# A change to a kernel

A Trainium2 kernel in Tile. Each change is traced through the code before it is run; then its result is given, and at the end why.

## The inputs

From the reference program:

~~~python
kernel_name = 'mk_perceiver_d4_seqx_r4_0a58b2'
~~~

The reference program's inputs, by name, type and shape:

~~~text
x: float32 [1, 128, 256]
ctx_768: float32 [1, 12544, 192]
mask_BxS2_bf1: bool [1, 12544]
L0_xattn_Wq: float32 [256, 256]
L0_xattn_Wk: float32 [192, 256]
L0_xattn_Wv: float32 [192, 256]
L0_xattn_Wo: float32 [256, 256]
L0_attn_W_qkv: float32 [768, 256]
L0_attn_b_qkv: float32 [768]
L0_attn_W_out: float32 [256, 256]
L0_attn_b_out: float32 [256]
L0_attn_W_gate: float32 [256, 256]
L0_attn_b_gate: float32 [256]
L0_attn_scale_gain: float32 [11, 16]
L0_attn_W_qscale: float32 [11, 16]
L0_attn_identity_bypass: float32 [16]
L0_ffn_gate_w: float32 [8, 256]
L0_ffn_w_gate: float32 [8, 1024, 256]
L0_ffn_w_up: float32 [8, 1024, 256]
L0_ffn_w_down: float32 [8, 256, 1024]
L1_xattn_Wq: float32 [256, 256]
L1_xattn_bq: float32 [256]
L1_xattn_Wk: float32 [192, 256]
L1_xattn_bk: float32 [256]
L1_xattn_Wv: float32 [192, 256]
L1_xattn_bv: float32 [256]
L1_xattn_Wo: float32 [256, 256]
L1_xattn_bo: float32 [256]
L1_attn_w_qkv: float32 [256, 768]
L1_attn_wo: float32 [256, 256]
L1_attn_lambda_q1: float32 [16]
L1_attn_lambda_q2: float32 [16]
L1_attn_lambda_k1: float32 [16]
L1_attn_lambda_k2: float32 [16]
L1_attn_norm_w: float32 [16, 16]
L1_ffn_router_w: float32 [8, 256]
L1_ffn_w1: float32 [8, 1024, 256]
L1_ffn_b1: float32 [8, 1024]
L1_ffn_w2: float32 [8, 256, 1024]
L1_ffn_b2: float32 [8, 256]
L2_xattn_Wq: float32 [256, 256]
L2_xattn_bq: float32 [256]
L2_xattn_Wk: float32 [192, 256]
L2_xattn_bk: float32 [256]
L2_xattn_Wv: float32 [192, 256]
L2_xattn_bv: float32 [256]
L2_xattn_Wo: float32 [256, 256]
L2_xattn_bo: float32 [256]
L2_attn_wq: float32 [256, 256]
L2_attn_wk: float32 [256, 256]
L2_attn_wv: float32 [256, 256]
L2_attn_wo: float32 [256, 256]
L2_ffn_Ws: float32 [256, 8]
L2_ffn_bs: float32 [8]
L2_ffn_W1: float32 [8, 256, 1024]
L2_ffn_b1: float32 [8, 1024]
L2_ffn_W2: float32 [8, 1024, 256]
L2_ffn_b2: float32 [8, 256]
L3_xattn_Wq: float32 [256, 1024]
L3_xattn_Wk: float32 [192, 1024]
L3_xattn_Wv: float32 [192, 1024]
L3_xattn_Wo: float32 [1024, 256]
L3_xattn_bo: float32 [256]
L3_xattn_q_down: float32 [256, 32]
L3_xattn_q_up: float32 [32, 1024]
L3_xattn_q_alpha: float32 [1]
L3_xattn_k_down: float32 [192, 32]
L3_xattn_k_up: float32 [32, 1024]
L3_xattn_k_alpha: float32 [1]
L3_xattn_v_down: float32 [192, 32]
L3_xattn_v_up: float32 [32, 1024]
L3_xattn_v_alpha: float32 [1]
L3_xattn_o_down: float32 [1024, 32]
L3_xattn_o_up: float32 [32, 256]
L3_xattn_o_alpha: float32 [1]
L3_xattn_Wk_ipa: float32 [192, 1024]
L3_xattn_Wv_ipa: float32 [192, 1024]
L3_attn_w_q: float32 [16, 64, 256]
L3_attn_w_k: float32 [16, 64, 256]
L3_attn_w_v: float32 [16, 64, 256]
L3_attn_w_o: float32 [1024, 256]
L3_ffn_Wg: float32 [256, 8]
L3_ffn_W1: float32 [8, 256, 1024]
L3_ffn_b1: float32 [8, 1024]
L3_ffn_W2: float32 [8, 1024, 256]
L3_ffn_b2: float32 [8, 256]
L3_ffn_Ws1: float32 [256, 1024]
L3_ffn_bs1: float32 [1024]
L3_ffn_Ws2: float32 [1024, 256]
L3_ffn_bs2: float32 [256]
~~~

## The kernel

This version passes the check below. Parts that the changes do not touch are left out, as marked.

~~~python
import math
from contextlib import ExitStack
import numpy as np
import concourse.bacc as bacc
import concourse.bass as bass
import concourse.tile as tile
from concourse import mybir
# ... lines 8 to 13 stand in the diff
ALU = mybir.AluOpType
AX = mybir.AxisListType
PSUM = bass.MemoryType.PSUM
P = 128
D = 256
CD = 192
CB = CD - P
H = 16
S2 = 12544
SB = 512
HB = SB // 2
NSB = -(-S2 // SB)
N_IPA = 4
NE = 8
FF = 1024
RANK = 32
# ... lines 30 to 32 left out
CLAMP = 10000.0
NEG = -1.0e30
def bc(ap, axis, n):
    ap = ap.unsqueeze(axis)
    shape = list(ap.shape)
    shape[axis] = n
    return ap.to_broadcast(shape)
class Net:
    def __init__(self, tc, d, ctx):
        self.tc, self.nc, self.d, self.ctx = tc, tc.nc, d, ctx
        pool = lambda name, bufs, **kw: ctx.enter_context(tc.tile_pool(name=name, bufs=bufs, **kw))
        self.cp = pool("const", 1)
        self.wp = pool("weights", 4)
        self.wsp = pool("wsmall", 4)
        self.rowp = pool("rows", 4)
        self.xp = pool("xres", 2)
# ... lines 49 to 65 stand in the diff
        return self.ppr.tile([P, 2, SB], F32, tag="pair", name="pair")
    def tr(self):
        return self.ptr.tile([P, 4, P], F32, tag="tr", name="tr")
    def acc(self):
        return self.pacc.tile([P, 512], F32, tag="acc", name="acc")
    def stat(self, n=H, tag=None):
        return self.sp.tile([P, n], F32, tag=tag or f"st{n}", name=f"st{n}")
    def mm(self, out, pairs):
        n = len(pairs)
        for i, (lhsT, rhs) in enumerate(pairs):
            self.nc.tensor.matmul(out, lhsT, rhs, start=(i == 0), stop=(i == n - 1))
    def evac(self, out, in_):
# ... lines 78 to 80 left out
        else:
            self.nc.scalar.copy(out, in_)
    def tt(self, out, a, b, op):
        self.nc.vector.tensor_tensor(out, a, b, op)
    def stt(self, out, a, s, b, op0, op1, **kw):
        self.nc.vector.scalar_tensor_tensor(out, a, s, b, op0, op1, **kw)
    def ts(self, out, a, s1, s2, op0, op1=None):
        if op1 is None:
            self.nc.vector.tensor_scalar(out, a, s1, None, op0)
        else:
            self.nc.vector.tensor_scalar(out, a, s1, s2, op0, op1)
    def wbig(self, name):
        return self.wp.tile([P, 2048], F32, tag="w", name=name)
    def load_w(self, src, chunks, n, name, rows=P):
# ... lines 95 to 101 left out
    def load_kv(self, src, n, name, pool=None):
        if pool is not None:
            v = pool.tile([P, 2, n], F32, tag=name, name=name, bufs=1)
        else:
            t = self.wsp.tile([P, 520], F32, tag="ws", name=name) if 2 * n <= 520 else self.wbig(name)
            v = t[:, : 2 * n].rearrange("p (k n) -> p k n", k=2)
        self.nc.sync.dma_start(v[:, 0, :], src[:P])
        for i in range(2):
            self.nc.sync.dma_start(v[i * CB : (i + 1) * CB, 1, :], src[P:])
        return v
# ... lines 112 to 115 left out
    def load_row(self, src, n, pool=None):
        t = (pool or self.rowp).tile([1, n], F32, tag=f"row{n}", name=f"row{n}")
        self.nc.sync.dma_start(t, src)
        return t
    def all_rows(self, src, n, name, pool=None):
        t = (pool or self.ap).tile([P, n], F32, tag=f"bc{n}", name=name)
        self.nc.sync.dma_start(t, src.to_broadcast([P, n]))
        return t
    def group_mask(self, n, w, val, name):
        t = self.cp.tile([P, n], F32, tag=name, name=name)
        g = self.nc.gpsimd
        g.memset(t, val)
        g.affine_select(out=t, in_=t, pattern=[[-w, n]], compare_op=ALU.is_ge, fill=0.0, base=0, channel_multiplier=1)
        g.affine_select(out=t, in_=t, pattern=[[w, n]], compare_op=ALU.is_ge, fill=0.0, base=w - 1, channel_multiplier=-1)
        return t
    def constants(self):
        nc, cp = self.nc, self.cp
        self.ident = cp.tile([P, P], F32, tag="ident", name="ident")
# ... lines 134 to 163 stand in the diff
        nc.gpsimd.dma_start(m8, self.d["mask"])
        mf = pool.tile([nr, P], F32, tag="mf", name="mf")
        nc.vector.tensor_copy(mf, m8)
        self.ts(mf, mf, 0.0, None, ALU.is_gt)
        some = self.stat(1)
        nc.vector.tensor_reduce(some[:nr], mf, AX.X, ALU.max)
        t = self.tr()
        nc.tensor.transpose(t[:1, 0, :nr], some[:nr], self.ident[:nr, :nr])
        top = self.stat(1)
        nc.vector.tensor_reduce(top[:1], t[:1, 0, :nr], AX.X, ALU.max)
        p = self.ps()
        self.mm(p[:, :1], [(self.ones[:1, :], top[:1])])
        self.any = self.cp.tile([P, 1], F32, tag="any", name="any")
# ... lines 177 to 184 stand in the diff
        nc.vector.bn_stats(st, x)
        mv = self.sp.tile([P, nc.vector.BN_AGGR_DIM], F32, tag="mv", name="mv")
        nc.vector.bn_aggr(mv, st)
        r = self.stat(1)
        self.ts(r, mv[:, 1:2], 1e-5, None, ALU.add)
        nc.scalar.activation(r, r, AF.Sqrt)
        nc.vector.reciprocal(r, r)
        xn = self.ap.tile([P, D], F32, tag="xn", name="xn")
        self.ts(xn, x, mv[:, 0:1], r, ALU.subtract, ALU.mult)
        return xn
    def transposed(self, src, n, pool=None, tag="xT", bufs=2):
        out = (pool or self.ap).tile([P, n, P], F32, tag=tag, name=tag, bufs=bufs)
        for i in range(0, n, 4):
            k = min(4, n - i)
            t = self.tr()
            for j in range(k):
                self.nc.tensor.transpose(t[:, j, :], src[:, (i + j) * P : (i + j + 1) * P], self.ident)
# ... lines 202 to 205 left out
    def residual(self, x, p):
        y = self.xp.tile([P, D], F32, tag="x", name="x")
        self.tt(y, x, p, ALU.add)
        return y
    def project_out(self, x, o, w, extra=(), pool=None, n=2):
        oT = self.transposed(o, n, pool, "oT")
        p = self.ps()
        self.mm(p[:, :D], [(oT[:, c, :], w[:, c, :]) for c in range(n)] + list(extra))
        return self.residual(x, p[:, :D])
    def softmax(self, out, src, shape):
        nc, (a, b) = self.nc, shape
        m = self.stat(a)
        nc.vector.tensor_reduce(m, src, AX.X, ALU.max)
        self.tt(out, src, bc(m, 2, b), ALU.subtract)
        nc.scalar.activation(out, out, AF.Exp)
        s = self.stat(a)
# ... lines 222 to 227 stand in the diff
            total = self.attend_in(pool, keep, *args)
# ... lines 229 to 286 stand in the diff
                nc.scalar.copy(v[:, c : c + 3 : 2, :, :hd], of)
            else:
                for i, at, m in parts:
                    nc.scalar.copy(v[:m, at, :, :hd], of[:m, i])
        def pieces(b, n, u):
            kT = pool.tile([P, kg, SB], F32, tag="kT", name="kT")
            v = vs[units.index((b, n, u)) % len(vs)]
            todo = [lambda g=g: keys(b, n, u, kT, g) for g in range(0, kg, 2)]
            todo += [lambda c=c: values(b, n, u, v, c) for c in range(2) if n > c * P]
            return (kT, v), todo
        units = [(b, n, u) for b, n in blocks for u in range(nu)]
        steps = [(b, n, u, i) for b, n, u in units for i in range(len(quads[u]))]
        made, todo = {}, []
        made[units[0]], todo = pieces(*units[0])
        for make in todo:
            make()
        todo, state = [], {}
        def scores(s):
            b, n, u, qd = steps[s]
# ... lines 306 to 312 stand in the diff
                p = self.pair()
                for i in range(2):
# ... lines 315 to 334 stand in the diff
                least[u] = neg
        def turned(s):
            b, n, u, qd = steps[s]
            out = []
            for i, e in enumerate(state.pop(s)):
                t = self.tr()
                nch = -(-n // P)
                for c in range(nch):
# ... lines 343 to 349 stand in the diff
                if full < nch:
                    copy(eT[: n - full * P, full, :], t[: n - full * P, full, :])
                out.append(eT)
            state[s] = out
        def weighted(s):
            b, n, u, qd = steps[s]
            _, v = made[b, n, u]
            if qd == 0:
                state[b, u] += (self.acc(),)
            a = state[b, u][3]
            eTs = state.pop(s)
            nch = -(-n // P)
            for first, c in ((first, c) for first in range(0, 4, across) for c in range(nch)):
                kc = min(P, n - c * P)
                for i, eT in list(enumerate(eTs))[first : first + across]:
                    at = 4 // across * qd + i // across
                    r = slice(i % across * width, (i % across + 1) * width)
                    o = a[r, at * P : (at + 1) * P]
                    nc.tensor.matmul(
                        o, v[:kc, c, quads[u][qd][i][3], :], eT[:kc, c, :], start=c == 0, stop=c == nch - 1
                    )
            if qd == len(quads[u]) - 1:
                del made[b, n, u]
                oT = pool.tile([P, hpu // across * P], F32, tag="oT", name="oT", bufs=1)
                self.evac(oT, a[:, : hpu // across * P])
                ready.append((u, oT, *state.pop((b, u))[:3]))
        def fold():
            u, oT, neg, old, sums = ready.pop()
            t = self.tr()
# ... lines 379 to 397 stand in the diff
            if s < n_steps:
                b, n, u, qd = steps[s]
                scores(s)
                if qd == 0:
                    at = units.index((b, n, u)) + 1
                    if at < len(units):
                        made[units[at]], todo = pieces(*units[at])
            if ready:
                fold()
            if 0 <= s - 2 < n_steps:
                weighted(s - 2)
            if s < n_steps:
                left = len(quads[u]) - qd
                for _ in range(-(-len(todo) // left)):
                    todo.pop(0)()
# ... lines 413 to 419 stand in the diff
            r = self.stat(hpu)
            self.nc.vector.reciprocal(r.unsqueeze(2), t[:, :, hd : hd + 1])
            for qd, quad in enumerate(quads[u]):
                first, step = quad[0][3], quad[1][3] - quad[0][3]
# ... lines 424 to 465 stand in the diff
        with self.tc.tile_pool(name=name, bufs=2) as pool:
            xT = self.normed(x)
            wq = self.load_w(d[f"{name}_Wq"], 2, D, "wq")
            bq = self.load_row(d[f"{name}_bq"], D)
            wk = self.load_kv(d[f"{name}_Wk"], D, "wk")
            wv = self.load_kv(d[f"{name}_Wv"], D, "wv")
            bk = self.load_column(d[f"{name}_bk"], pool, "bk")
            bv = self.all_rows(d[f"{name}_bv"], D, "bv", pool)
            wo = self.load_w(d[f"{name}_Wo"], 2, D, "wo")
# ... lines 475 to 505 stand in the diff
        nc.vector.memset(many, float(S2))
        p = self.ps()
        self.mm(p[:, :D], [(xT[:, k, :], wq[:, k, :]) for k in range(2)] + [(self.ones[:1, :], bq)])
        q = pool.tile([P, D], F32, tag="gq", name="gq", bufs=1)
        nc.vector.tensor_copy(q, p[:, :D])
        p = self.ps()
        self.mm(p[:, :D], [(wide[:, k, :], wk[:, k, :]) for k in range(2)] + [(many, bk)])
        self.tt(q, q, p[:, :D], ALU.mult)
        self.tt(q, q, q, ALU.not_equal)
        found = self.stat(1)
        nc.vector.tensor_reduce(found, q, AX.X, ALU.max)
        p = self.ps()
        self.mm(p[:, :1], [(self.ones, found)])
        nc.vector.tensor_copy(found, p[:, :1])
        self.ts(found, found, 0.0, None, ALU.is_gt)
        bad = pool.tile([P, D], F32, tag="bad", name="bad", bufs=1)
        nc.vector.tensor_copy(bad, found.to_broadcast([P, D]))
        p = self.ps()
        self.mm(p[:, :D], [(wide[:, k, :], wv[:, k, :]) for k in range(2)])
        mean = pool.tile([P, D], F32, tag="mean", name="mean", bufs=1)
        self.stt(mean, p[:, :D], 1.0 / S2, bv, ALU.mult, ALU.add)
        return bad, mean
    def l3_xattn(self, x):
        nc, d = self.nc, self.d
        dims = H * 64
        with self.tc.tile_pool(name="x3", bufs=2) as pool:
            xT = self.normed(x)
            qd = self.load_w(d["L3_xattn_q_down"], 2, RANK, "qd")
# ... lines 534 to 539 left out
            low = pool.tile([RANK, P], F32, tag="low", name="low")
            self.ts(low, p[:RANK, :P], rate[:RANK, 0:1], None, ALU.mult)
            qu = self.load_w(d["L3_xattn_q_up"], 1, dims, "qu", rows=RANK)
            wq = self.load_w(d["L3_xattn_Wq"], 2, dims, "wq")
            qz = pool.tile([P, 8, P], F32, tag="qz", name="qz", bufs=1)
# ... lines 545 to 550 left out
            with self.tc.tile_pool(name="ipa", bufs=1) as ipa:
                self.l3_ipa(ipa, o, qz)
            made = []
            for i, k in ((1, "k"), (2, "v")):
# ... lines 555 to 557 left out
                up = self.load_w(d[f"L3_xattn_{k}_up"], 1, dims, "up", rows=RANK)
                w = self.load_kv(d[f"L3_xattn_W{k}"], dims, "w")
                for c in range(2):
                    for n in range(0, dims, 512):
                        p = self.ps()
                        self.mm(p, [(down[:RANK, c * P : (c + 1) * P], up[:, 0, n : n + 512])])
                        part = w[:, c, n : n + 512]
                        self.stt(part, p, rate[:, i : i + 1], part, ALU.mult, ALU.add)
                made.append(w)
            wk, wv = made
            od = self.load_w(d["L3_xattn_o_down"], 8, RANK, "od")
            ou = self.wsp.tile([P, 520], F32, tag="ws", name="ou")
            nc.sync.dma_start(ou[:RANK, :D], d["L3_xattn_o_up"])
            bo = self.load_row(d["L3_xattn_bo"], D)
# ... lines 572 to 580 stand in the diff
                self.mm(p[:RANK, :P], [(od[:, c, :], oT[:, c, :]) for c in range(8)])
                low = last.tile([RANK, P], F32, tag="low", name="low")
                self.ts(low, p[:RANK, :P], rate[:RANK, 3:4], None, ALU.mult)
                p = self.ps()
                self.mm(
                    p[:, :D],
                    [(oT[:, c, :], wo[:, c, :]) for c in range(8)] + [(self.ones[:1, :], bo), (low, ou[:RANK, :D])],
                )
                return self.residual(x, p[:, :D])
    def l3_ipa(self, pool, o, qz):
        nc, d = self.nc, self.d
        dims, n = H * 64, N_IPA
        wk = self.load_kv(d["L3_xattn_Wk_ipa"], dims, "wki")
        wv = self.load_kv(d["L3_xattn_Wv_ipa"], dims, "wvi")
# ... lines 595 to 601 stand in the diff
            self.mm(p[:, g * n : (g + 1) * n], [(wk[rows[k], k, g * P : (g + 1) * P], last[k]) for k in range(2)])
        kT = pool.tile([P, 8 * n], F32, tag="kTi", name="kTi")
        nc.vector.tensor_copy(kT, p[:, : 8 * n])
        e = pool.tile([P, H, n], F32, tag="ei", name="ei")
        for t in range(2):
            p = self.ps()
            s = slice(t * 64, t * 64 + 64)
            for g in range(8):
                self.mm(p[:, g * n : (g + 1) * n], [(qz[s, g, :], kT[s, g * n : (g + 1) * n])])
            self.softmax(e[:, t::2, :], p[:, : 8 * n].rearrange("p (h k) -> p h k", h=8), (8, n))
        t = self.tr()
        nc.tensor.transpose(t[: H * n, 0, :], e.rearrange("p h k -> p (h k)"), self.ident)
        eT = pool.tile([H * n, P], F32, tag="eTi", name="eTi")
        nc.vector.tensor_copy(eT, t[: H * n, 0, :])
        many = pool.tile([P, 2, H, n], F32, tag="many", name="many")
        for k in range(2):
            nc.vector.tensor_copy(many[rows[k], k], bc(last[k], 1, H))
        m4 = self.group_mask(H, n, 1.0, "m4")
        for half in range(2):
# ... lines 621 to 633 left out
    def l0_attn(self, x):
        nc, d = self.nc, self.d
        with self.tc.tile_pool(name="a0", bufs=2) as pool:
            wide = pool.tile([P, 2 * P], F32, tag="wide", name="wide", bufs=1)
# ... lines 638 to 650 left out
            xT = self.normed(x)
# ... lines 652 to 707 left out
    def weights_among(self, pool, qT, kT, ng, hpg, mask, scale, causal=None):
        nc = self.nc
        per = max(1, 4 // hpg)
# ... lines 711 to 751 left out
        with self.tc.tile_pool(name="a1", bufs=2) as pool:
# ... lines 753 to 762 left out
            kT = pool.tile([P, 2, P], F32, tag="kT", name="kT", bufs=1)
# ... lines 764 to 798 left out
        with self.tc.tile_pool(name="a2", bufs=2) as pool:
# ... lines 800 to 828 left out
        with self.tc.tile_pool(name="a3", bufs=2) as pool:
# ... lines 830 to 857 left out
    def routed(self, xT, w, bias=None):
        w = self.load_w(w, 2, NE, "router")
        pairs = [(xT[:, k, :], w[:, k, :]) for k in range(2)]
# ... lines 861 to 873 left out
                wide = pool.tile([P, P], F32, tag="wide", name="wide")
# ... lines 875 to 878 left out
                ahead = pool.tile([P, P], F32, tag="ahead", name="ahead")
# ... lines 880 to 888 left out
        before = pool.tile([P, NE, NE], F32, tag="before", name="before", bufs=1)
# ... lines 890 to 909 left out
    def experts(self, pool, x, xT, jobs):
        nc = self.nc
        sums = [x]
# ... lines 913 to 949 left out
        def output(h, w2, b2, gate):
            p = self.acc()
            pairs = [(h[:, f, :], w2[:, f, :]) for f in range(8)]
# ... lines 953 to 958 left out
        made = None
        for job in jobs:
            now = hidden(job)
            if made is not None:
                output(*made)
            made = now
# ... lines 965 to 970 left out
    def l0_ffn(self, x):
        d = self.d
        with self.tc.tile_pool(name="f0", bufs=2) as pool:
            xT = self.normed(x)
# ... lines 975 to 981 left out
    def l1_ffn(self, x):
        d = self.d
        with self.tc.tile_pool(name="f1", bufs=2) as pool:
            xT = self.normed(x)
# ... lines 986 to 996 left out
    def l2_ffn(self, x):
        d = self.d
        with self.tc.tile_pool(name="f2", bufs=2) as pool:
            xT = self.normed(x)
# ... lines 1001 to 1011 left out
    def l3_ffn(self, x):
        d = self.d
        with self.tc.tile_pool(name="f3", bufs=2) as pool:
            xT = self.normed(x)
# ... lines 1016 to 1025 left out
            jobs.append(("silu", 0.1, d["L3_ffn_Ws1"], None, d["L3_ffn_Ws2"], b1[:, NE * 8 :], d["L3_ffn_bs2"]))
            return self.experts(pool, x, xT, jobs)
    def phases(self):
        return [
            self.l0_xattn, self.l0_attn, self.l0_ffn,
            lambda x: self.xattn_biased(x, "L1_xattn", True), self.l1_attn, self.l1_ffn,
            lambda x: self.xattn_biased(x, "L2_xattn", False), self.l2_attn, self.l2_ffn,
            self.l3_xattn, self.l3_attn, self.l3_ffn,
        ]
    def run(self, out, which=range(12)):
# ... lines 1036 to 1042 stand in the diff
        self.nc.sync.dma_start(out, x)
        self.banks.close()
def layout(inputs):
    a = {k: np.asarray(v) for k, v in inputs.items()}
    given = {"x": a["x"][0], "mask": a["mask_BxS2_bf1"].view(np.uint8).reshape(S2 // P, P)}
    ctx = np.zeros((CD, NSB * SB), np.float32)
    ctx[:, :S2] = a["ctx_768"][0].T
    given["ctxA"] = ctx[:P, :S2]
    given["ctxB"] = ctx[P:].reshape(CB, NSB, 2, HB).transpose(1, 2, 0, 3).reshape(NSB, P, HB)
# ... lines 1052 to 1091 left out
~~~

## The check

Each version is built for the chip and then run in the instruction-level simulator with its race detector on. The run must end, and the outputs must be finite and agree with the reference within bounds. A version can fail by a data race, a semaphore race, a deadlock, NaN or inf, wrong values, a read of memory that it has not written, or a refusal by the build. The simulator fills memory that was never written with NaN and refuses most reads of bytes that still belong to an earlier tile. Tile gives a tile its slot at its first write; tiles of one tag take their slots in the order in which the code first writes them, while other ready work may be reordered; a deadlock over slots is found when the kernel is built.

## Change 1, to the kernel above

~~~diff
--- before.py
+++ after.py
@@ -8,6 +8,7 @@
 from concourse.bass_utils import run_bass_kernel_spmd
 from concourse.masks import make_identity
 F32 = mybir.dt.float32
+BF16 = mybir.dt.bfloat16
 U32 = mybir.dt.uint32
 U8 = mybir.dt.uint8
 AF = mybir.ActivationFunctionType
@@ -49,17 +50,18 @@
         self.ap = pool("act", 2)
         self.sp = pool("stat", 4)
         self.dp = pool("dram", 1, space=bass.MemoryType.DRAM)
-        self.ptr = pool("ptr", 2, space=PSUM)
-        self.pacc = pool("pacc", 2, space=PSUM)
+        self.banks = ExitStack()
         self.singles()
         self.turn = 0
-    def singles(self):
-        self.banks = ExitStack()
-        self.pps = self.banks.enter_context(self.tc.tile_pool(name="pps", bufs=4, space=PSUM))
-    def pairs(self):
+    def psum(self, **pools):
         self.banks.close()
         self.banks = ExitStack()
-        self.ppr = self.banks.enter_context(self.tc.tile_pool(name="ppr", bufs=2, space=PSUM))
+        for name, bufs in pools.items():
+            setattr(self, name, self.banks.enter_context(self.tc.tile_pool(name=name, bufs=bufs, space=PSUM)))
+    def singles(self):
+        self.psum(ptr=2, pacc=2, pps=4)
+    def pairs(self):
+        self.psum(ptr=2, pacc=2, ppr=2)
     def ps(self):
         return self.pps.tile([P, 512], F32, tag="ps", name="ps")
     def pair(self):
@@ -134,30 +136,31 @@
         make_identity(nc, self.ident)
         self.ones = cp.tile([P, P], F32, tag="ones", name="ones")
         nc.gpsimd.memset(self.ones, 1.0)
+        self.ones16 = cp.tile([P, P], BF16, tag="ones16", name="ones16")
+        nc.vector.tensor_copy(self.ones16, self.ones)
         self.m16 = self.group_mask(8, 16, 1.0, "m16")
         self.even = cp.tile([P, 2], F32, tag="even", name="even")
         for s in range(2):
             nc.vector.tensor_reduce(self.even[:, s : s + 1], self.m16[:, s::2], AX.X, ALU.add)
-        self.at16 = cp.tile([P, 1], F32, tag="at16", name="at16")
-        nc.vector.tensor_reduce(self.at16, self.ident.rearrange("p (t e) -> p t e", e=32)[:, :, 16:17], AX.XY, ALU.add)
         self.m64 = self.group_mask(2, 64, 1.0, "m64")
         self.below = cp.tile([P, P], F32, tag="below", name="below")
         nc.gpsimd.affine_select(
             out=self.below, in_=self.ones, pattern=[[-1, P]], compare_op=ALU.is_gt, fill=0.0, base=0, channel_multiplier=1
         )
-    def load_context(self):
+    def context(self, pool, ahead):
         nc, d = self.nc, self.d
-        self.ctxA, self.ctxB = [], []
-        for b in range(NSB):
-            n = min(SB, S2 - b * SB)
-            t = self.cp.tile([P, n], F32, tag=f"ctxA{b}", name=f"ctxA{b}")
-            nc.scalar.dma_start(t, d["ctxA"][:, b * SB : b * SB + n])
-            self.ctxA.append(t)
-            t = self.cp.tile([P, HB], F32, tag=f"ctxB{b}", name=f"ctxB{b}")
-            nc.scalar.dma_start(t, d["ctxB"][b])
-            self.ctxB.append(t)
-        with self.tc.tile_pool(name="mask", bufs=1) as pool:
-            self.load_mask(pool)
+        made = []
+        def get(k, until=None):
+            while len(made) <= k + ahead and (until is None or len(made) < until):
+                b = len(made) % NSB
+                n = min(SB, S2 - b * SB)
+                a = pool.tile([P, SB], F32, tag="ctxA", name="ctxA", bufs=ahead + 2)
+                nc.sync.dma_start(a[:, :n], d["ctxA"][:, b * SB : b * SB + n])
+                c = pool.tile([P, HB], F32, tag="ctxB", name="ctxB", bufs=ahead + 2)
+                nc.sync.dma_start(c, d["ctxB"][b])
+                made.append((a, c))
+            return made[k]
+        return get
     def load_mask(self, pool):
         nc, nr = self.nc, S2 // P
         m8 = pool.tile([nr, P], U8, tag="m8", name="m8")
@@ -177,8 +180,14 @@
         nc.vector.tensor_copy(self.any, p[:, :1])
         self.ts(mf, mf, 1.0, -NEG, ALU.subtract, ALU.mult)
         self.ts(mf, mf, self.any[:nr], None, ALU.mult)
-        self.mask_row = self.dp.tile([nr, P], F32, tag="maskrow", name="maskrow")
-        nc.gpsimd.dma_start(self.mask_row, mf)
+        m16 = pool.tile([nr, P], BF16, tag="m16", name="m16")
+        nc.vector.tensor_copy(m16, mf)
+        self.mask_row = self.dp.tile([nr, P], BF16, tag="maskrow", name="maskrow")
+        nc.gpsimd.dma_start(self.mask_row, m16)
+        t = self.tr()
+        nc.tensor.transpose(t[:, 0, :nr], mf, self.ident[:nr, :nr])
+        self.mask_col = self.cp.tile([P, nr], F32, tag="maskcol", name="maskcol")
+        nc.vector.tensor_copy(self.mask_col, t[:, 0, :nr])
     def layernorm(self, x):
         nc = self.nc
         st = self.sp.tile([P, nc.vector.BN_STATS_DIM], F32, tag="bn", name="bn")
@@ -222,6 +231,165 @@
         nc.vector.tensor_reduce(s, out, AX.X, ALU.add)
         nc.vector.reciprocal(s, s)
         self.tt(out, out, bc(s, 2, b), ALU.mult)
+    def attend_twice(self, keep, o, qz, wk, wv, bias=None, masked=False, clip=None, sums=None):
+        self.psum(px=1, pkv=2)
+        with self.tc.tile_pool(name="twice", bufs=2) as pool:
+            self.attend_twice_in(pool, o, qz, wk, wv, bias, masked, clip, sums)
+        self.singles()
+    def attend_twice_in(self, pool, o, qz, wk, wv, bias, masked, clip, sums):
+        nc = self.nc
+        tiles = [slice(32 * t, 32 * t + 32) for t in range(4)]
+        two = lambda: self.pkv.tile([P, 2, SB], F32, tag="kv", name="kv")
+        x = self.px.tile([P, 4, 2, HB], F32, tag="x", name="scores")
+        kTs = [pool.tile([P, SB], F32, tag=f"kT{b}", name="kT", bufs=1) for b in range(NSB)]
+        vs = [pool.tile([P, 4, 8, 17], F32, tag=f"v{b}", name="v", bufs=1) for b in range(NSB)]
+        for v in vs:
+            nc.gpsimd.memset(v[:, :, :, 16:17], 1.0)
+        wide = pool.tile([P, 2, 4, 32], F32, tag="wide", name="wide", bufs=1)
+        nc.gpsimd.memset(wide, 0.0)
+        rows = None
+        if masked:
+            rows = [pool.tile([P, SB], BF16, tag=f"mask{i}", name="mask", bufs=1) for i in range(3)]
+            for r in rows:
+                nc.gpsimd.memset(r, 0.0)
+        if sums is not None:
+            nc.gpsimd.memset(sums, 0.0)
+        context = self.context(pool, 1)
+        halves = lambda b: [(i, slice(i * CB, i * CB + CB)) for i in range(2) if S2 - b * SB > i * HB]
+        started = {}
+        def project(g, b, first):
+            ctxA, ctxB = context(g * NSB + b, 2 * NSB)
+            cols = slice(g * P, g * P + P)
+            if first:
+                if g == 0 and sums is not None:
+                    n = HB * len(halves(b))
+                    nc.gpsimd.tensor_tensor(sums[:, :n], sums[:, :n], ctxA[:, :n], ALU.add)
+                    nc.gpsimd.tensor_tensor(sums[:, SB:], sums[:, SB:], ctxB, ALU.add)
+                p = started[g, b] = two()
+                for i, r in halves(b):
+                    k = ctxA[:, i * HB : (i + 1) * HB]
+                    nc.tensor.matmul(p[:, i, :HB], wk[:, 0, cols], k, start=True, stop=False, skip_group_check=True)
+                for i, r in halves(b):
+                    for c in range(2):
+                        at = p[:, i, HB + c * P : HB + c * P + P]
+                        k = ctxA[:, i * HB + c * P : i * HB + c * P + P]
+                        nc.tensor.matmul(at, k, wv[:, 0, cols], start=False, stop=False, skip_group_check=True)
+                return
+            p = started.pop((g, b))
+            for i, r in halves(b):
+                nc.tensor.matmul(p[:, i, :HB], wk[r, 1, cols], ctxB[r, :], start=False, stop=True, skip_group_check=True)
+            for c in range(2):
+                for i, r in halves(b):
+                    at = p[:, i, HB + c * P : HB + c * P + P]
+                    k = ctxB[r, c * P : c * P + P]
+                    nc.tensor.matmul(at, k, wv[r, 1, cols], start=False, stop=True, skip_group_check=True)
+            n = len(halves(b))
+            to = kTs[b].rearrange("p (i k) -> p i k", i=2)[:, :n]
+            if bias is None:
+                nc.scalar.copy(to, p[:, :n, :HB])
+            else:
+                nc.scalar.activation(to, p[:, :n, :HB], AF.Identity, bias=bias[:, g : g + 1])
+            to = vs[b].rearrange("p (i c) h e -> p i (c h) e", i=2)[:, :n, :, :16]
+            nc.scalar.copy(to, p[:, :n, HB:].rearrange("p i (h e) -> p i h e", e=16))
+        def highest(g, b, i, s, at, parts):
+            k = slice(i * HB, (i + 1) * HB)
+            if masked:
+                for t, r in enumerate(tiles):
+                    nc.tensor.matmul(
+                        x[:, t, at, :], self.ones16[r, :], rows[b % 3][r, k], start=True, stop=False, skip_group_check=True
+                    )
+            for t, r in enumerate(tiles):
+                nc.tensor.matmul(
+                    x[:, t, at, :], qz[r, g, s, :], kTs[b][r, k], start=not masked, stop=True, skip_group_check=True
+                )
+            nc.vector.tensor_reduce(parts[:, s, :, 2 * b + i], x[:, :, at, :], AX.X, ALU.max)
+        def lowered(parts):
+            neg = self.stat(8, "neg8").rearrange("p (s t) -> p s t", s=2)
+            nc.vector.tensor_reduce(neg, parts, AX.X, ALU.max, negate=True)
+            if clip is not None:
+                self.ts(neg, neg, -clip, clip, ALU.max, ALU.min)
+            short = self.sp.tile([P, 2, 4], BF16, tag="short", name="short")
+            for j in range(2):
+                nc.vector.tensor_copy(short, neg)
+                nc.vector.tensor_copy(wide[:, :, :, j], short)
+                self.tt(neg, neg, wide[:, :, :, j], ALU.subtract)
+            nc.vector.tensor_copy(wide[:, :, :, 2], neg)
+            p = two()
+            for s in range(2):
+                nc.tensor.transpose(p[:, 0, s * P : s * P + P], wide[:, s].rearrange("p t e -> p (t e)"), self.ident)
+            m = pool.tile([P, HB], BF16, tag="low", name="low", bufs=1)
+            nc.vector.tensor_copy(m, p[:, 0, :HB])
+            return m
+        def lower(m, at, stop):
+            for t, r in enumerate(tiles):
+                nc.tensor.matmul(x[:, t, at, :], self.ones16[r, :], m[r, :], start=True, stop=stop, skip_group_check=True)
+        def weights(g, c, m, floor):
+            at, k = c % 2, slice(c % 4 * P, c % 4 * P + P)
+            lower(m, at, False)
+            for t, r in enumerate(tiles):
+                q = qz[r, g].rearrange("p s q -> p (s q)")
+                nc.tensor.matmul(x[:, t, at, :], kTs[c // 4][r, k], q, start=False, stop=True, skip_group_check=True)
+            e = pool.tile([P, 4, HB], F32, tag="e", name="e", bufs=4)
+            bias = self.mask_col[:, c : c + 1] if masked else 0.0
+            if floor is None:
+                nc.scalar.activation(e, x[:, :, at, :], AF.Exp, bias=bias)
+            else:
+                self.stt(e, x[:, :, at, :], 0.0, floor, ALU.min, ALU.max)
+                nc.scalar.activation(e, e, AF.Exp)
+            return e
+        def weighted(c, e, acc):
+            for s in range(2):
+                for t in range(4):
+                    nc.tensor.matmul(
+                        acc[32 * t : 32 * t + 17, s, :P], vs[c // 4][:, c % 4, 2 * t + s, :], e[:, t, s * P : s * P + P],
+                        start=c == 0, stop=c == S2 // P - 1,
+                    )
+        for g in range(2):
+            if g == 0:
+                for b in range(2):
+                    project(g, b, True)
+                    project(g, b, False)
+            parts = pool.tile([P, 2, 4, 2 * NSB - 1], F32, tag="parts", name="parts", bufs=1)
+            for b in range(NSB):
+                if masked:
+                    src = self.mask_row.rearrange("c p -> (c p)")[b * SB : min(S2, b * SB + SB)].unsqueeze(0)
+                    nc.sync.dma_start(rows[b % 3][0:P:32, : src.shape[-1]], src.to_broadcast([4, src.shape[-1]]))
+                for i, _ in halves(b):
+                    for s in range(2):
+                        highest(g, b, i, s, s, parts)
+                    if b + 2 < NSB:
+                        project(g, b + 2, i == 0)
+            m = lowered(parts)
+            floor = None
+            if clip is not None:
+                lower(m, 0, True)
+                floor = pool.tile([P, 4, HB], F32, tag="floor", name="floor", bufs=1)
+                self.ts(floor, x[:, :, 0, :], -clip, None, ALU.add)
+            acc = two()
+            nc.vector.memset(acc[:, :, :P], 0.0)
+            last = []
+            for c in range(0, S2 // P, 2):
+                now = [(c + j, weights(g, c + j, m, floor)) for j in range(2)]
+                for j, e in last:
+                    weighted(j, e, acc)
+                last = now
+            if g == 0:
+                for b in range(2):
+                    project(1, b, True)
+                    project(1, b, False)
+            for j, e in last:
+                weighted(j, e, acc)
+            oT = pool.tile([P, 2, P], F32, tag="oT", name="oT", bufs=1)
+            nc.vector.tensor_copy(oT, acc[:, :, :P])
+            p = two()
+            for s in range(2):
+                nc.tensor.transpose(p[:, 0, s * P : s * P + P], oT[:, s, :], self.ident)
+            new = p[:, 0, :HB].rearrange("p (s t e) -> p s t e", s=2, t=4)
+            r = self.stat(8, "r8").rearrange("p (s t) -> p s t", s=2)
+            nc.vector.reciprocal(r.unsqueeze(3), new[:, :, :, 16:17])
+            to = o[:, g * P : g * P + P].rearrange("p (t s e) -> p s t e", s=2, e=16)
+            for s in range(2):
+                self.tt(to[:, s], new[:, s, :, :16], bc(r[:, s], 2, 16), ALU.mult)
     def attend(self, keep, *args):
         self.pairs()
         with self.tc.tile_pool(name="attend", bufs=2) as pool:
@@ -229,58 +397,50 @@
         self.banks.close()
         self.singles()
         return total
-    def attend_in(self, pool, keep, q_of, wk, wv, hd, kg, quads, bias, mask, clip, n_keys):
+    def attend_in(self, pool, keep, q_of, wk, wv, hd, kg, quads, n_keys):
         nc = self.nc
         nu = len(quads)
         hpu = 4 * len(quads[0])
         vd = hpu * hd
+        context = self.context(pool, 1)
         blocks = [(b, min(SB, n_keys - b * SB)) for b in range(NSB)]
         total = [keep.tile([P, hpu, hd + 1], F32, tag=f"total{u}", name=f"total{u}", bufs=1) for u in range(nu)]
         least = [None] * nu
-        width = 32 if hd == 16 else 64
+        width = 64
         across = P // width
-        vs = [pool.tile([P, 4, hpu, width], F32, tag=f"v{i}", name=f"v{i}", bufs=1) for i in range(3 if hd == 64 else 2)]
-        if hd == 16:
-            for v in vs:
-                nc.gpsimd.memset(v, 0.0)
-                nc.gpsimd.memset(v[:, :, :, hd : hd + 1], 1.0)
+        vs = [pool.tile([P, 4, hpu, width], F32, tag=f"v{i}", name=f"v{i}", bufs=1) for i in range(3)]
         def keys(b, n, u, kT, g):
             p = self.pair()
+            ctxA, ctxB = context(b, NSB)
             halves = [(i, min(HB, n - i * HB)) for i in range(2) if n > i * HB]
             for j in range(2):
                 for i, m in halves:
                     o = p[:, i, j * HB : j * HB + m]
-                    k = self.ctxA[b][:, i * HB : i * HB + m]
+                    k = ctxA[:, i * HB : i * HB + m]
                     nc.tensor.matmul(o, wk[:, 0, u, g + j, :], k, start=j == 0, stop=False, skip_group_check=True)
             for j in range(2):
                 for i, m in halves:
                     r = slice(i * CB, (i + 1) * CB)
                     o = p[:, i, j * HB : j * HB + m]
-                    k = self.ctxB[b][r, :m]
+                    k = ctxB[r, :m]
                     nc.tensor.matmul(o, wk[r, 1, u, g + j, :], k, start=False, stop=True, skip_group_check=True)
             for j in range(2):
                 to = kT[:, g + j, :].rearrange("p (i m) -> p i m", i=2)
                 of = p[:, :, j * HB : (j + 1) * HB]
                 if n < SB:
                     to, of = to[:, 0, :n], of[:, 0, :n]
-                if bias is None:
-                    nc.scalar.copy(to, of)
-                else:
-                    nc.scalar.activation(to, of, AF.Identity, bias=bias[:, g + j : g + j + 1])
-            if mask:
-                rows = self.mask_row.rearrange("c p -> (c p)")[b * SB : b * SB + n].unsqueeze(0)
-                for j in range(2):
-                    nc.sync.dma_start(kT[16::32, g + j, :n], rows.to_broadcast([4, n]))
+                nc.scalar.copy(to, of)
         def values(b, n, u, v, c):
             p = self.pair()
+            ctxA, ctxB = context(b, NSB)
             parts = [(i, c + 2 * i, min(P, n - (c + 2 * i) * P)) for i in range(2) if n > (c + 2 * i) * P]
             cols = slice(u * vd, (u + 1) * vd)
             for i, at, m in parts:
-                k = self.ctxA[b][:, at * P : at * P + m]
+                k = ctxA[:, at * P : at * P + m]
                 nc.tensor.matmul(p[:m, i, :vd], k, wv[:, 0, cols], start=True, stop=False)
             for i, at, m in parts:
                 r = slice(i * CB, (i + 1) * CB)
-                k = self.ctxB[b][r, c * P : c * P + m]
+                k = ctxB[r, c * P : c * P + m]
                 nc.tensor.matmul(p[:m, i, :vd], k, wv[r, 1, cols], start=False, stop=True)
             of = p[:, :, :vd].rearrange("p i (h e) -> p i h e", h=hpu)
             if len(parts) == 2 and parts[1][2] == P:
@@ -306,7 +466,7 @@
             kT, _ = made[b, n, u]
             if qd == 0:
                 neg = self.sp.tile([P, hpu], F32, tag=f"neg{u}", name="neg")
-                state[b, u] = (neg, least[u], self.stat(4, "sums") if hd == 64 else None)
+                state[b, u] = (neg, least[u], self.stat(4, "sums"))
             neg, old, sums = state[b, u][:3]
             out = []
             for half in range(2):
@@ -315,20 +475,17 @@
                     g, row, rows, h = quads[u][qd][2 * half + i]
                     r = slice(row, row + rows)
                     nc.tensor.matmul(p[:, i, :n], q_of(r, u, qd, 2 * half + i), kT[r, g, :n], start=True, stop=True)
-                src = p
-                if clip is not None:
-                    src = pool.tile([P, 2, SB], F32, tag="clipped", name="clipped")
-                    self.ts(src[:, :, :n], p[:, :, :n], -clip, clip, ALU.max, ALU.min)
                 at = slice(4 * qd + 2 * half, 4 * qd + 2 * half + 2)
                 m = neg[:, at] if old is None else self.stat(2)
-                nc.vector.tensor_reduce(m, src[:, :, :n], AX.X, ALU.max, negate=True)
+                nc.vector.tensor_reduce(m, p[:, :, :n], AX.X, ALU.max, negate=True)
                 if old is not None:
                     self.tt(neg[:, at], m, old[:, at], ALU.min)
                 for i in range(2):
                     e = pool.tile([P, SB], F32, tag="e", name="e", bufs=8)
                     j = 4 * qd + 2 * half + i
-                    sum_ = None if sums is None else sums[:, j : j + 1]
-                    nc.scalar.activation(e[:, :n], src[:, i, :n], AF.Exp, bias=neg[:, j : j + 1], accum_out=sum_)
+                    nc.scalar.activation(
+                        e[:, :n], p[:, i, :n], AF.Exp, bias=neg[:, j : j + 1], accum_out=sums[:, j : j + 1]
+                    )
                     out.append(e)
             state[s] = out
             if qd == len(quads[u]) - 1:
@@ -343,7 +500,7 @@
                     kc = min(P, n - c * P)
                     nc.tensor.transpose(t[:kc, c, :], e[:, c * P : c * P + kc], self.ident)
                 eT = pool.tile([P, 4, P], F32, tag="eT", name="eT", bufs=6)
-                copy = nc.scalar.copy if clip is not None or i % 2 else nc.vector.tensor_copy
+                copy = nc.scalar.copy if i % 2 else nc.vector.tensor_copy
                 full = n // P
                 if full:
                     copy(eT[:, :full, :], t[:, :full, :])
@@ -379,19 +536,16 @@
             for i in range(hpu // across):
                 nc.tensor.transpose(t[:, i, :], oT[:, i * P : (i + 1) * P], self.ident)
             new = t[:, : hpu // across, :].rearrange("p i (t e) -> p (i t) e", e=width)
-            cols = hd if sums is not None else hd + 1
             if old is None:
-                nc.vector.tensor_copy(total[u][:, :, :cols], new[:, :, :cols])
-                if sums is not None:
-                    nc.vector.tensor_copy(total[u][:, :, hd : hd + 1], sums.unsqueeze(2))
+                nc.vector.tensor_copy(total[u][:, :, :hd], new)
+                nc.vector.tensor_copy(total[u][:, :, hd : hd + 1], sums.unsqueeze(2))
                 return
             f = self.stat(hpu)
             self.tt(f, neg, old, ALU.subtract)
             nc.scalar.activation(f, f, AF.Exp)
             self.tt(total[u], total[u], bc(f, 2, hd + 1), ALU.mult)
-            self.tt(total[u][:, :, :cols], total[u][:, :, :cols], new[:, :, :cols], ALU.add)
-            if sums is not None:
-                self.tt(total[u][:, :, hd : hd + 1], total[u][:, :, hd : hd + 1], sums.unsqueeze(2), ALU.add)
+            self.tt(total[u][:, :, :hd], total[u][:, :, :hd], new, ALU.add)
+            self.tt(total[u][:, :, hd : hd + 1], total[u][:, :, hd : hd + 1], sums.unsqueeze(2), ALU.add)
         ready = []
         n_steps = len(steps)
         for s in range(n_steps + 3):
@@ -413,7 +567,7 @@
             if 0 <= s - 1 < n_steps:
                 turned(s - 1)
         return total
-    def attended(self, o, total, quads, hd, add=False):
+    def attended(self, o, total, quads, hd):
         hpu = 4 * len(quads[0])
         heads = o.rearrange("p (h e) -> p h e", e=hd)
         for u, t in enumerate(total):
@@ -424,42 +578,28 @@
                 first += u * hpu
                 to = heads[:, first : first + 3 * step + 1 : step, :]
                 at = slice(4 * qd, 4 * qd + 4)
-                if add:
-                    self.tt(t[:, at, :hd], t[:, at, :hd], bc(r[:, at], 2, hd), ALU.mult)
-                    self.tt(to, to, t[:, at, :hd], ALU.add)
-                else:
-                    self.tt(to, t[:, at, :hd], bc(r[:, at], 2, hd), ALU.mult)
+                self.tt(t[:, at, :hd], t[:, at, :hd], bc(r[:, at], 2, hd), ALU.mult)
+                self.tt(to, to, t[:, at, :hd], ALU.add)
+    def queries(self, pool, qz, g, pairs, scale):
+        p = self.ps()
+        self.mm(p[:, :P], pairs)
+        for s in range(2):
+            self.ts(qz[:, g, s, :], p[:, :P], scale, self.even[:, s : s + 1], ALU.mult, ALU.mult)
     def l0_xattn(self, x):
         nc, d = self.nc, self.d
         with self.tc.tile_pool(name="x0", bufs=2) as pool:
             xT = self.normed(x)
             wq = self.load_w(d["L0_xattn_Wq"], 2, D, "wq")
-            wk2 = self.load_kv(d["L0_xattn_Wk"], D, "wk", pool)
-            wk = pool.tile([P, 2, 1, 4, P], F32, tag="wk0", name="wk0", bufs=1)
-            nc.vector.memset(wk, 0.0)
-            nc.vector.tensor_copy(
-                wk.rearrange("p k u g (t e) -> p k (u g t) e", t=4)[:, :, :, :16], wk2.rearrange("p k (h e) -> p k h e", h=H)
-            )
+            wk = self.load_kv(d["L0_xattn_Wk"], D, "wk")
             wv = self.load_kv(d["L0_xattn_Wv"], D, "wv")
             wo = self.load_w(d["L0_xattn_Wo"], 2, D, "wo")
-            wq4 = pool.tile([P, 2, H, 32], F32, tag="wq0", name="wq0", bufs=1)
-            nc.vector.memset(wq4, 0.0)
-            nc.vector.tensor_copy(wq4[:, :, :, :16], wq.rearrange("p k (h e) -> p k h e", h=H))
-            qz = pool.tile([P, 4, P], F32, tag="qz", name="qz", bufs=1)
             scale = self.stat(1)
             self.ts(scale, self.any, 0.25, None, ALU.mult)
-            for g in range(4):
-                p = self.ps()
-                self.mm(
-                    p[:, :P],
-                    [(wq4[:, k, 4 * g : 4 * g + 4, :].rearrange("p h e -> p (h e)"), xT[:, k, :]) for k in range(2)],
-                )
-                self.ts(qz[:, g, :], p[:, :P], scale, self.at16, ALU.mult, ALU.add)
-            quads = [[[(g, 32 * t, 32, 4 * g + t) for t in range(4)] for g in range(4)]]
-            q_of = lambda r, u, qd, i: qz[r, qd, :]
-            total = self.attend(pool, q_of, wk, wv, 16, 4, quads, None, True, None, S2)
+            qz = pool.tile([P, 2, 2, P], F32, tag="qz", name="qz", bufs=1)
+            for g in range(2):
+                self.queries(pool, qz, g, [(wq[:, k, g * P : (g + 1) * P], xT[:, k, :]) for k in range(2)], scale)
             o = self.ap.tile([P, D], F32, tag="o", name="o")
-            self.attended(o, total, quads, 16)
+            self.attend_twice(pool, o, qz, wk, wv, masked=True)
             return self.project_out(x, o, wo)
     def xattn_biased(self, x, name, guarded):
         nc, d = self.nc, self.d
@@ -475,31 +615,24 @@
             bo = self.load_row(d[f"{name}_bo"], D)
             qz = pool.tile([P, 2, 2, P], F32, tag="qz", name="qz", bufs=1)
             for g in range(2):
-                p = self.ps()
                 c = slice(g * P, (g + 1) * P)
-                self.mm(p[:, :P], [(wq[:, k, c], xT[:, k, :]) for k in range(2)] + [(bq[:, c], self.ones[:1, :])])
-                for s in range(2):
-                    self.ts(qz[:, g, s, :], p[:, :P], 0.25, self.even[:, s : s + 1], ALU.mult, ALU.mult)
-            guard = self.nan_guard(pool, xT, wq, bq, wk, wv, self.load_row(d[f"{name}_bk"], D), bv) if guarded else None
-            wk5 = wk.rearrange("p k (u g e) -> p k u g e", u=1, g=2)
-            quads = [[[(g, 32 * t, 32, 8 * g + 2 * t + s) for t in range(4)] for g in range(2) for s in range(2)]]
-            q_of = lambda r, u, qd, i: qz[r, qd // 2, qd % 2, :]
-            total = self.attend(pool, q_of, wk5, wv, 16, 2, quads, bk, False, CLAMP if guarded else None, S2)
+                pairs = [(wq[:, k, c], xT[:, k, :]) for k in range(2)] + [(bq[:, c], self.ones[:1, :])]
+                self.queries(pool, qz, g, pairs, 0.25)
             o = self.ap.tile([P, D], F32, tag="o", name="o")
-            self.attended(o, total, quads, 16)
+            sums = None
+            if guarded:
+                sums = pool.tile([P, SB + HB], F32, tag="sums", name="sums", bufs=1)
+            self.attend_twice(pool, o, qz, wk, wv, bk, clip=CLAMP if guarded else None, sums=sums)
             self.tt(o, o, bv, ALU.add)
             if guarded:
-                bad, mean = guard
+                bad, mean = self.nan_guard(pool, sums, xT, wq, bq, wk, wv, self.load_row(d[f"{name}_bk"], D), bv)
                 nc.vector.copy_predicated(o, bad.bitcast(U32), mean)
             return self.project_out(x, o, wo, [(self.ones[:1, :], bo)])
-    def nan_guard(self, pool, xT, wq, bq, wk, wv, bk, bv):
+    def nan_guard(self, pool, totals, xT, wq, bq, wk, wv, bk, bv):
         nc = self.nc
-        parts = pool.tile([P, 2, NSB], F32, tag="parts", name="parts", bufs=1)
-        for b in range(NSB):
-            nc.vector.tensor_reduce(parts[:, 0, b : b + 1], self.ctxA[b], AX.X, ALU.add)
-            nc.vector.tensor_reduce(parts[:, 1, b : b + 1], self.ctxB[b], AX.X, ALU.add)
         sums = self.stat(2)
-        nc.vector.tensor_reduce(sums, parts, AX.X, ALU.add)
+        nc.vector.tensor_reduce(sums[:, 0:1], totals[:, :SB], AX.X, ALU.add)
+        nc.vector.tensor_reduce(sums[:, 1:2], totals[:, SB:], AX.X, ALU.add)
         wide = pool.tile([P, 2, P], F32, tag="wide", name="wide", bufs=1)
         nc.vector.tensor_copy(wide, bc(sums, 2, P))
         many = pool.tile([1, P], F32, tag="many", name="many", bufs=1)
@@ -572,9 +705,9 @@
             wk5 = wk.rearrange("p k (u g e) -> p k u g e", u=4, g=2)
             quads = [[[(g, 64 * t, 64, 2 * g + t) for g in range(2) for t in range(2)]] for u in range(4)]
             q_of = lambda r, u, qd, i: qz[r, 2 * u + i // 2, :]
-            total = self.attend(pool, q_of, wk5, wv, 64, 2, quads, None, False, None, S2 - N_IPA)
+            total = self.attend(pool, q_of, wk5, wv, 64, 2, quads, S2 - N_IPA)
             wo = self.load_w(d["L3_xattn_Wo"], 8, D, "wo")
-            self.attended(o, total, quads, 64, add=True)
+            self.attended(o, total, quads, 64)
             with self.tc.tile_pool(name="out3", bufs=1) as last:
                 oT = self.transposed(o, 8, last, "oT3", bufs=1)
                 p = self.ps()
@@ -595,7 +728,11 @@
         end = S2 - (NSB - 1) * SB
         half = (end - 1) // HB
         r = slice(half * CB, (half + 1) * CB)
-        last = [self.ctxA[-1][:, end - n : end], self.ctxB[-1][r, end - n - half * HB : end - half * HB]]
+        ctxA = pool.tile([P, n], F32, tag="lastA", name="lastA")
+        nc.sync.dma_start(ctxA, d["ctxA"][:, S2 - n :])
+        ctxB = pool.tile([P, n], F32, tag="lastB", name="lastB")
+        nc.sync.dma_start(ctxB, d["ctxB"][NSB - 1][:, end - n - half * HB : end - half * HB])
+        last = [ctxA, ctxB[r, :]]
         rows = [slice(0, P), r]
         p = self.ps()
         for g in range(8):
@@ -1036,7 +1173,8 @@
         x = self.xp.tile([P, D], F32, tag="x", name="x")
         self.nc.sync.dma_start(x, self.d["x"])
         self.constants()
-        self.load_context()
+        with self.tc.tile_pool(name="mask", bufs=1) as pool:
+            self.load_mask(pool)
         phases = self.phases()
         for i in which:
             x = phases[i](x)
~~~

### Trace

1. Hunks in order.
- Header: adds `BF16`.
- PSUM: `psum(**pools)` closes and reopens all PSUM pools.
- `constants`: adds `ones16`, drops `at16`.
- `context`: streams tags `ctxA` and `ctxB` with `ahead + 2` slots in place of resident context.
- `load_mask`: bf16 `mask_row`, new `mask_col`.
- `attend_twice`: new two-pass softmax with `px`, `pkv`, `kT{b}`, `v{b}`, `wide`, `parts`, `low`, `e`, `floor`.
- `attend_in` and `attended`: hd 64 only, context now streamed.
- `queries`: new helper. `l0_xattn` and `xattn_biased` use the new path.
- `nan_guard`: runs after attention, from `sums`.
- `l3_ipa`: loads its last four columns. `run`: calls `load_mask` only.

2. PSUM capacity. `singles` is 2+2+4 = 8 banks. `pairs` is 2+2+2·2 = 8. In the new phase, `x` is [4,2,256] fp32 = 8 KiB = 4 banks, and `pkv=2` tiles of 4 KiB make 4 more, so 8. Inside it only `two()` and `x` are used; `tr`, `ps` and `acc()` are not called. `attend` closes `banks` and `singles` closes the same empty stack again, which does nothing.

3. Context slots. `while len(made) <= k + ahead` with k=0 makes blocks 0 and 1; k=1 adds 2; k=24 adds index 25, which is block 0 for g=1; k=49 is limited by `until=50`. Live tiles are k and k+1, with three slots. In the L3 loop all four units of block b share `made[b]`, and the `left` count drains `todo` before the next unit, so b only rises. No tile is requested again after its slot has moved on.

4. `project` bits. Bank i gets `start=True` on columns 0..255, which clears the whole bank's bits. The value matmuls with `start=False` on columns 256..511 then overwrite, as the PSUM page of the Trainium skill states for clear bits. The second part adds onto set bits in both halves. Does a row-tile clash occur? In the second part i=0 uses rows 0–63 into bank 0 and i=1 uses rows 64–127 into bank 1, so different 64-row tiles never share a bank. Block 24 has n = 256, so `halves` gives i=0 only and `p[:, :1]` is read, all of it written.

5. `pkv` slots. In the key loop b ≤ 22 has two halves, so `project(..., True)` and then `False` both run; one tile is open. `lowered` takes and drops one. `acc` holds one while `project(1, 0)` and `project(1, 1)` take the other in turn. Could those wait on `acc`? Slots come from a free pool, and the projections need `vs[0..1]`, whose readers c=0..7 ran long before; the pending `last` is c=96, 97. No cycle is visible. At g=1 blocks 0 and 1 are ready and 2..24 are projected in the loop.

6. Pass one. For each t, `x[:, t, at, :]` lies in bank t and only row tile t writes it, both for the mask and for q·k. A start in half `at=1` clears bits of the finished `at=0` half but leaves its data, and that half takes no more additions. `parts` index 2b+i runs 0..48 in a dimension of 49, all written. Reads by VectorE against TensorE writes in one bank are ordered by the dependency tracking, which works on whole banks.

7. Mask operands. `rows` is zeroed, then partitions 0, 32, 64 and 96 receive the row; `ones16[r]` times it yields the mask once per tile. Block 24 writes 256 columns and reads 256. Masked keys hold about -1e30 and never win the maximum. In pass two keys are on partitions, and `mask_col[:, c]` comes from transposing the 98×128 `mf`, so it matches key c·128+p.

8. `lowered`. The negated maximum splits into bf16 high, bf16 next and a remainder in columns 0, 1, 2 of each 32; the rest are zero. After the transpose, row 32t+j holds component j for (s, q). The cast to bf16 is exact for two and tiny in error for the third. `lower` sums the 32 rows, giving -max per query on every key.

9. Pass two. `lower(m, at, False)` starts, then `kTs[c // 4][r, k]` adds onto set bits. `weights(c+1)` starts `at=1` only after `at=0` is complete in TensorE queue order. ScalarE reading half 0 while TensorE starts half 1 of the same bank would collide, but the bank-level tracking orders them.
Clip: with max above C, `neg=-C` and min 0 gives s−C or 0. With all below −C, floor is 0 and gives 0. Both equal the clipped softmax.

10. `weighted`. Output is partitions 32t..32t+16, bank s, with `start=c == 0`. Bits clear per bank × quadrant, so the four t groups are independent. Are rows 17–31 read unwritten? `nc.vector.memset(acc[:, :, :P], 0.0)` wrote them, and the matmul leaves their data. `v` column 16 is 1.0 from the memset, and ScalarE writes only `:16`. `e` has four slots for two pairs. c runs 0..97, 98 being even; chunks 2 and 3 of `vs[24]` are never read.

11. Head order. Value chunk 2i+c is keys i·256+c·128, matching `"p (i c) h e"`. Head 2t+s occupies rows 32t+16s, matching `even[:, s]`, `vs[..., 2 * t + s, :]` and the output `"(t s e)"`. Column 16 of each 32 in `new` is the positive sum. One PSUM input plus SBUF `r` is legal.

12. SBUF. Twice, guarded: 51200 + 54400 + 1024 + 1568 + 16384 + 4096 + 1024 + 512 + 6144 + 3072 = 139424 bytes. Its `L1_xattn` pool adds about 11.8 KB, so about 151.2 KB, plus 0.65 KB more constants. The earlier L0 phase held 75776 of context, 63488 of attend tiles and about 13.4 KB in `x0`, together about 152.6 KB, over the same weight pools. The new peak is not larger.

13. `nan_guard`. `sums` is zeroed, then 25 additions on GpSimd touch SBUF only; block 24 adds 256 columns of `ctxA` and a zero-padded `ctxB`. It runs after `singles`, so `ps` exists. `wq`, `wk`, `wv` and `wo` fit their four-slot pools and remain live.

14. `l3_ipa`. end=256, half=0, r=0:64, columns 252:256 of block 24. `ctxB[r, :]` matches `rows[1]`. In `fold`, `new` has width 64 = hd, so shapes agree.

15. Weighing. No fault was found. The riskiest accesses are the interleaved groups without `skip_group_check` in `acc`, covered by separate quadrants, and rows 17–31, closed by the `acc` memset. The forecast is a pass, with leftover risk in builder checks on the new forms.

Verdict before the run: it passes the check (chance of passing: 82 in 100).

### Result

The version passed the check.

## Why change 1 passed

A near version was refused by the build:

~~~text
ValueError: Not enough space for pool "twice" with 143.15625 kb per partition, max_allocated=0 in MemoryType.SB. There was 137.28125 kb per partition left
  Pool allocated at kernel.py:238
  line 1227, in kernel: nc = program(given)
  line 1222, in program: with tile.TileContext(nc) as tc, ExitStack() as ctx:
~~~

From that version to this one:

~~~diff
--- before.py
+++ after.py
@@ -144,6 +144,4 @@
             nc.vector.tensor_reduce(self.even[:, s : s + 1], self.m16[:, s::2], AX.X, ALU.add)
         self.m64 = self.group_mask(2, 64, 1.0, "m64")
-        self.below_clip = cp.tile([P, 1], F32, tag="clip", name="clip")
-        nc.gpsimd.memset(self.below_clip, -CLAMP)
         self.below = cp.tile([P, P], F32, tag="below", name="below")
         nc.gpsimd.affine_select(
@@ -257,5 +255,5 @@
         if sums is not None:
             nc.gpsimd.memset(sums, 0.0)
-        context = self.context(pool, 2)
+        context = self.context(pool, 1)
         halves = lambda b: [(i, slice(i * CB, i * CB + CB)) for i in range(2) if S2 - b * SB > i * HB]
         started = {}
@@ -332,9 +330,11 @@
                 q = qz[r, g].rearrange("p s q -> p (s q)")
                 nc.tensor.matmul(x[:, t, at, :], kTs[c // 4][r, k], q, start=False, stop=True, skip_group_check=True)
-            e = pool.tile([P, 4, HB], F32, tag="e", name="e", bufs=5)
+            e = pool.tile([P, 4, HB], F32, tag="e", name="e", bufs=4)
             bias = self.mask_col[:, c : c + 1] if masked else 0.0
-            nc.scalar.activation(e, x[:, :, at, :], AF.Exp, bias=bias)
-            if floor is not None:
-                self.stt(e, e, 1.0, floor, ALU.min, ALU.max)
+            if floor is None:
+                nc.scalar.activation(e, x[:, :, at, :], AF.Exp, bias=bias)
+            else:
+                self.stt(e, x[:, :, at, :], 0.0, floor, ALU.min, ALU.max)
+                nc.scalar.activation(e, e, AF.Exp)
             return e
         def weighted(c, e, acc):
@@ -365,5 +365,5 @@
                 lower(m, 0, True)
                 floor = pool.tile([P, 4, HB], F32, tag="floor", name="floor", bufs=1)
-                nc.scalar.activation(floor, x[:, :, 0, :], AF.Exp, bias=self.below_clip)
+                self.ts(floor, x[:, :, 0, :], -clip, None, ALU.add)
             acc = two()
             nc.vector.memset(acc[:, :, :P], 0.0)
~~~

The tightest place is SBUF in the guarded phase, where pool `"twice"` keeps all 25 `kT{b}` tiles (51200 bytes) and all 25 `v{b}` tiles (54400 bytes) resident.

The near version asked for 143.15625 kb with 137.28125 kb left, so it was 5.875 KiB over. Two differing lines account for the fit. `self.context(pool, 1)` in place of `self.context(pool, 2)` cuts `bufs=ahead + 2` from four to three, which saves 2048 + 1024 = 3072 bytes. `bufs=4` in place of `bufs=5` on tag `e` saves one tile of 4 × 256 × 4 = 4096 bytes.

Together that is 7168 bytes, or 7 KiB. The pool becomes 136.15625 KiB = 139424 bytes, 1.125 KiB below the space that the message states. Either cut alone would leave the pool too large for that figure. The rule comes from the message: a pool must fit in the bytes left per partition.

The smaller counts still suffice. The context needs blocks k and k+1, and three slots hold them. Tag `e` holds one pair being made and one pending in `last`, which is four tiles.

The trace in hindsight. The forecast was right. Step 12 decided it. Its sum of 139424 bytes is exact, and adding the near version's 7168 bytes gives 146592 bytes, the 143.15625 kb of the message. It closed space by comparison with the passing kernel and formed no direct margin, which is 1.125 KiB against the stated 137.28125 kb.

Step 13 is false in "25 additions on GpSimd": `project` issues two `nc.gpsimd.tensor_tensor` calls per block, so 25 blocks give 50. Its claim that the weights fit their four-slot pools rests partly on the left-out body of `load_w`.

The result settles, for the checker, the doubts over builder checks in step 15 and over `pkv` slots in step 5. Chip behaviour was not run.

To carry over. When a two-pass attention keeps every block's keys and values resident in SBUF, add up the new pool in bytes, each tag times its `bufs`, and compare it with the space left, because one extra slot of a 4 KiB tile can decide the build.
